# A change to a kernel

A Trainium2 kernel in raw Bass. Each change is traced through the code before it is run; then its result is given, and at the end why.

## The inputs

The reference program's inputs, by name, type and shape:

~~~text
x: float32 [4, 256, 256]
itok_BxS_13_99985: int32 [4, 256]
ctx_2048: float32 [4, 256, 256]
mask_BxSx4224_bf0: bool [4, 256, 528]
g_xattn: float32 [4]
g_ffn: float32 [4]
L0_ffn_router_w: float32 [64, 256]
L0_ffn_router_bias: float32 [64]
L0_ffn_gate_w: float32 [64, 64, 256]
L0_ffn_up_w: float32 [64, 64, 256]
L0_ffn_down_w: float32 [64, 256, 64]
L0_ffn_sh_gate_w: float32 [2, 256, 256]
L0_ffn_sh_up_w: float32 [2, 256, 256]
L0_ffn_sh_down_w: float32 [2, 256, 256]
L1_xattn_Wi: float32 [768, 16]
L1_xattn_bi: float32 [16]
L1_xattn_Wf: float32 [768, 16]
L1_xattn_bf: float32 [16]
L1_xattn_ln_scale: float32 [256]
L1_ffn_A: float32 [8, 64, 256]
L1_ffn_Bw: float32 [8, 256, 64]
L1_ffn_Wg: float32 [8, 256]
L2_xattn_wq: float32 [256, 256]
L2_xattn_wk: float32 [256, 256]
L2_xattn_wv: float32 [256, 256]
L2_xattn_wo: float32 [256, 256]
L2_ffn_w_gate: float32 [1024, 256]
L2_ffn_w_up: float32 [1024, 256]
L2_ffn_w_down: float32 [256, 1024]
L3_xattn_W_qkv: float32 [768, 256]
L3_xattn_W_o: float32 [256, 256]
L3_xattn_beta_q: float32 []
L3_xattn_beta_k: float32 []
L3_xattn_gate: float32 []
L3_xattn_log_tau: float32 []
L3_ffn_w1: float32 [1024, 256]
L3_ffn_w2: float32 [256, 1024]
~~~

## The kernel

This version passes the check below. Parts that the changes do not touch are left out, as marked.

~~~python
from contextlib import ExitStack
import concourse.bass as bass
from concourse import mybir
ALU = mybir.AluOpType
ACT = mybir.ActivationFunctionType
AX = mybir.AxisListType
F32 = mybir.dt.float32
BF16 = mybir.dt.bfloat16
F16 = mybir.dt.float16
I32 = mybir.dt.int32
U32 = mybir.dt.uint32
P = 128
B, S, D = 4, 256, 256
N = B * S
KD = D // P
TB = S // P
NT = N // P
E0, VOCAB = 4, 12500
PER = VOCAB // E0
E, K, F, CAP = 64, 4, 64, 32
SLOTS = E * CAP
ST = SLOTS // P
EP = P // CAP
SF = 512
NF = SF // P
NH, DH = 16, 16
# ... lines 27 to 31 left out
CLIP = 54
MAGIC = 12582912.0
FAR = 1048576.0
# ... lines 35 to 60 left out
def flamingo(nc, a, out):
    ctx = ExitStack()
    with ctx:
        def sb(name, shape, dt=F32):
            return ctx.enter_context(nc.sbuf_tensor(name, shape, dt))
        def sem(name):
            return ctx.enter_context(nc.semaphore(name))
        bank = [ctx.enter_context(nc.psum_tensor(f"bank{i}", [P, 512], F32)) for i in range(8)]
# ... lines 69 to 74 left out
        def pair(ap, n=TB):
            return ap.rearrange("p (j n) -> p j n", j=n)
        X = sb("X", [P, NT, D])
        HN = sb("HN", [P, NT, D])
        HT = sb("HT", [P, KD, N])
        CN = sb("CN", [P, NT, D])
# ... lines 81 to 84 left out
        onesb = sb("onesb", [P, P], BF16)
        before = sb("before", [P, P], BF16)
# ... lines 87 to 98 left out
        WK = sb("WK", [P, 4096])
        WK2 = sb("WK2", [P, 2048])
        SH = sb("SH", [P, 3072])
        ph = sb("ph", [P, 5120])
        def big_of(b, lo, hi):
            return ph[:, lo:hi] if b == B - 1 else big[:, 3072 * b + lo:3072 * b + hi]
        tokb = ar[:, 0:N].bitcast(I32)
        ge = ar[:, N:2 * N].bitcast(BF16).rearrange("p (i n) -> p i n", i=2)
        maskb = ar[:, 2 * N:4 * N].bitcast(BF16).rearrange("p (e n) -> p e n", e=E0)
        hm = [HM[:, 2048 * q:2048 * (q + 1)].rearrange("p (e k n) -> p e k n", e=E0, k=KD) for q in range(2)]
        gm = [WK[:, 2048 * q:2048 * (q + 1)].rearrange("p (e k n) -> p e k n", e=E0, k=KD) for q in range(2)]
        gz = [WK2[:, 1024 * q:1024 * q + 512] for q in range(2)]
        def logits(b):
            return bank[6][:, 0:TB * E] if b == 0 else bank[7][:, TB * E * (b - 1):TB * E * b]
        SG = pair(SH[:, 0:1024])
        SU = pair(SH[:, 1024:2048])
        SD = pair(SH[:, 2048:3072], NF)
        HS = pair(HM[:, 0:4096], NF)
# ... lines 117 to 143 stand in the diff
        slot = sb("slot", [P, NT, K], U32)
        SSL = pair(ph[:, 1536:2560], 2)
        xgt = [m[:, D * q:D * (q + 1)] for m in (ph[:, 2560:3584], WK[:, 2048:3072]) for q in range(4)]
        xgT = ph[:, 3584:4096].rearrange("p (q k n) -> p q k n", q=2, k=KD)
        sil = sb("sil", [P, 2, P])
        he = sb("he", [P, 2, 2, 2 * CAP])
        ye = pair(ph[:, 4096:5120], 4)
        G4 = [m.rearrange("p (k d) -> p k d", k=K) for m in (WK[:, 0:1024], WK[:, 1024:2048], ph[:, 0:1024], ph[:, 1024:2048])]
        RING = 6
        ew = [big[:, 1536 * q:1536 * (q + 1)] for q in range(RING)]
        egw = [pair(m[:, 0:512]) for m in ew]
        euw = [pair(m[:, 512:1024]) for m in ew]
        edw = [pair(m[:, 1024:1536]) for m in ew]
# ... lines 157 to 162 left out
        rows = pair(WK[:, 2048:4096], 8)
        IF = WK[:, 2048:2560]
        fgt = rows[:, 1, :]
        e1, lf, Fc = (rows[:, r, :] for r in range(2, 5))
        CG = WK[:, 2048 + 1280:2048 + 1792]
        cm, ga = rows[:, 5, :], rows[:, 6, :]
        nx = rows[:, 7, :]
        rest = big[:, 3072:3584]
        WU = big[:, 3584:3840]
        GC = ex[:].rearrange("p t e -> p (t e)")
# ... lines 173 to 178 left out
        V1 = HM[:, 0:NT * NH * 17].rearrange("p (t h c) -> p t h c", t=NT, c=17)
        VALUES = NT * NH * 17
# ... lines 181 to 185 left out
        heads_of = [ar[:, 0:TB * NH * 17], ph[:, 0:TB * NH * 17]]
        HR = [m.rearrange("p (j h c) -> p j h c", j=TB, c=17) for m in heads_of]
# ... lines 188 to 194 left out
        vmean = big[:, 5664:5664 + NT * NH]
# ... lines 196 to 201 left out
        JOBS = {0: ("turn", 1), 1: ("gates", 1), 3: ("state", 0), 5: ("turn", 2), 7: ("rows", 1), 8: ("turn", 3),
                9: ("gates", 2), 10: ("inter", 0), 12: ("state", 1), 13: ("heads", 0), 15: ("heads", 1),
                16: ("inter", 1), 17: ("rows", 2), 20: ("state", 2), 21: ("heads", 2), 23: ("heads", 3),
# ... lines 205 to 208 left out
        FIRST = [("turn", 0), ("gates", 0), ("rows", 0)]
        LAST = [("turn", B + 1), ("heads", 6), ("heads", 7)]
        ORDER = FIRST + [JOBS[at] for at in sorted(JOBS)] + LAST
# ... lines 212 to 230 left out
        HM1 = [pair(WK[:, 1024 * b:1024 * (b + 1)]) for b in range(B)]
# ... lines 232 to 236 left out
        cached = [ph[:, 3072:4096], ph[:, 4096:5120], big[:, 8192:9216], ph[:, 2048:3072]]
# ... lines 238 to 244 left out
        PT = [pair(WK[:, 1024 * b:1024 * (b + 1)], 4) for b in range(B)]
# ... lines 246 to 248 left out
        mix = sb("mix", [P, 4])
        alpha = sb("alpha", [P, 1])
        coef = sb("coef", [P, 1])
        cf2 = sb("cf2", [P, 1])
        SC = KT
        WR = VN
        EX3 = [pair(big_of(b, 1536, 2048)) for b in range(B)]
        P3 = [pair(big_of(b, 2048, 2560)) for b in range(B)]
        top3 = sb("top3", [P, B, TB, 8])
        RAW = [ar[:, 0:2048], ar[:, 2048:4096], big[:, 9216:11264], ar[:, 0:2048], ar[:, 2048:4096]]
        QWS = [m.bitcast(BF16) for m in (WK2[:, 0:1024], WK2[:, 1024:2048], big[:, 11264:12288], big[:, 9216:10240],
                                         big[:, 10240:11264])]
        QNAMES = ("q2g", "q2u", "q2d", "q3a", "q3b")
# ... lines 262 to 268 stand in the diff
        wrec = sb("wrec", [P, NQ])
        amax = sb("amax", [P, TB])
        sx = sb("sx", [P, NT])
        rq = sb("rq", [P, NT])
        fg = sb("fg", [P, NT, 2])
        XQT = HM[:, 1536:2560].bitcast(BF16).rearrange("p (b k n) -> p b k n", b=B, k=KD)
        am1 = sb("am1", [P, B])
        sh1 = sb("sh1", [P, B])
        rh1 = sb("rh1", [P, B])
        fy1 = sb("fy1", [P, B])
        H = [big_of(b, 0, 1024) for b in range(B)]
        GS = [big_of(b, 1024, 2048) for b in range(B)]
        HQT = [pair(big_of(b, 2560, 3072).bitcast(BF16), KI) for b in range(B)]
        names = ("s_vec s_const s_tanh s_lnvar s_lnrstd s_norm s_turned s_ht s_out s_xout "
                 "s_hm s_z s_silu s_gm s_y0 "
                 "s_lg s_nmax s_ex s_m s_count s_slot s_hsg s_ssl s_hs s_ysh s_xsh s_rows s_xgturned s_xgT "
# ... lines 285 to 300 left out
        GROUPS = {"x0": ["x0"], "x1": ["x1"], "x2": ["x2"], "x3": ["x3"], "g": ["g"], "tokb": ["tokb"],
                  "ctxT": ["ctxT"],
                  "router": ["router", "rbias"], "shared": ["sg", "su", "sd", "ctx"],
                  "small": ["wi", "wf", "lnsc", "mix", "lg"] + [f"{g}{b}" for g in ("bi", "bf") for b in range(B)],
# ... lines 305 to 312 left out
        def to_all(name, n):
            return a[name].rearrange("(o n) -> o n", o=1).broadcast_to([P, n])
        xd = a["x"].rearrange("(b j p) d -> b p j d", b=B, j=TB)
        DMAS = [("tokb", tokb, to_all("tok", N)),
                ("x0", X[:, 0:TB, :], xd[0]), ("g", gates8[:], to_all("g", 8)),
                ("x1", X[:, TB:2 * TB, :], xd[1]), ("ctxT", CT[:], rows_of("ctxT")),
                ("x2", X[:, 2 * TB:3 * TB, :], xd[2]), ("x3", X[:, 3 * TB:4 * TB, :], xd[3]),
                ("router", RW[:], rows_of("router")), ("rbias", rbias[:], to_all("router_bias", E)),
                ("sg", SG, rows_of("sg")), ("su", SU, rows_of("su")), ("sd", SD, rows_of("sd")),
                ("ctx", CN[:], rows_of("ctx"))]
        for g, (w, bi) in enumerate((("wi", "bi"), ("wf", "bf"))):
            DMAS.append((w, WIF[:, g, :, 0:NH], rows_of(w)))
            for b in range(B):
                DMAS.append((f"{bi}{b}", bif[32 * b:32 * b + NH, g:g + 1], a[bi].rearrange("(h o) -> h o", o=1)))
        DMAS += [("lnsc", lns[:], to_all("lnsc", D)), ("lg", LG[:], rows_of("lg")), ("mix", mix[:], to_all("mix", 4))]
# ... lines 328 to 343 left out
        def _(sp):
# ... lines 345 to 359 left out
            for w in range(PRE):
# ... lines 361 to 389 left out
            for v, (j, b) in enumerate(ends):
                sp.wait_ge(s["s_xout"], v + 1)
                sp.dma_start(od[TB * b + j], X[:, TB * b + j, :]).then_inc(s["s_out"], 16)
            sp.wait_ge(s["s_out"], 16 * NT)
        @block.gpsimd
        def _(pool):
            def ln_rstd(b, count):
                pool.wait_ge(s["s_lnvar"], count)
                pool.tensor_tensor(rstd[:, b, :], ve[:, b, :], neghalf[:, 0:TB], ALU.pow)\
                    .then_inc(s["s_lnrstd"], 1)
            def ln_rstds(l):
                for b in range(B):
                    ln_rstd(b, B * l + b + 1)
            pool.memset(zer[:], 0.0)
            pool.memset(WIF[:], 0.0)
            pool.memset(bif[:], 0.0).then_inc(s["s_wif0"], 1)
            pool.memset(identf[:], 0.0)
            pool.memset(onesf[:], 1.0)
# ... lines 408 to 419 stand in the diff
            pool.affine_select(out=bm[:], in_=bm[:], compare_op=ALU.is_ge, fill=0.0, base=0,
# ... lines 421 to 426 stand in the diff
            pool.affine_select(out=identf[:], in_=identf[:], compare_op=ALU.not_equal, fill=1.0, base=0,
                               pattern=[[-1, P]], channel_multiplier=1).then_inc(s["s_wif0"], 1)
            pool.wait_ge(s["s_wif0"], 3)
            pool.affine_select(out=bm[:], in_=bm[:], compare_op=ALU.is_ge, fill=0.0, base=DH - 1,
                               pattern=[[DH, NH // 2], [0, 17]], channel_multiplier=-1)
            pool.tensor_copy(identb[:], identf[:]).then_inc(s["s_const"], 1)
            ln_rstds(0)
            ln_rstds(1)
            def slots_in(t):
                if t >= 4:
                    pool.wait_ge(s_xg[t % 4], 16 * (t // 4))
                if t >= 8:
                    pool.wait_ge(s["s_xgturned"], t - 7)
# ... lines 440 to 443 left out
            pool.wait_ge(s["s_slot"], B + 1)
            for t in range(8):
                slots_in(t)
            def rounded(w):
                pool.wait_ge(s["s_wsc"], max(w - PRE + 2, 1))
# ... lines 449 to 452 left out
                pool.tensor_scalar(QWS[w], RAW[w], -MAGIC, 1.0, ALU.add, ALU.mult).then_inc(s["s_qw"], 1)
# ... lines 454 to 464 left out
            for t in range(NT):
# ... lines 466 to 472 left out
                for k in range(K):
                    pool.indirect_dma_start(out=G4[q][:, k, :], out_offset=None, in_=y_dram,
                                            in_offset=bass.IndirectOffsetOnAxis(slot[:, t, k:k + 1], 0),
# ... lines 476 to 483 left out
            def head_rows(b):
                pool.wait_ge(s["s_r16"], b + 1)
                pool.tensor_tensor(hh, HRJ[b % 2][:, :, 0:DH], rs.unsqueeze(2).broadcast_to([P, TB * NH, DH]), ALU.mult)\
                    .then_inc(s["s_hh"], 1)
                pool.wait_ge(s["s_hh"], 3 * b + 1)
                pool.tensor_tensor(pair(hhf), pair(hhf), lns[:].unsqueeze(1).broadcast_to([P, TB, D]), ALU.mult)\
                    .then_inc(s["s_hh"], 1)
                pool.wait_ge(s["s_hh"], 3 * b + 2)
                xs = X[:, TB * b:TB * (b + 1), :]
# ... lines 493 to 505 left out
        def _(dve):
# ... lines 507 to 511 left out
            def link(ins):
                dve.wait_ge(s["s_vec"], mark(ins))
            def xb(b):
                return X[:, TB * b:TB * (b + 1), :]
            def ln_stats(b):
                for j in range(TB):
                    last = dve.bn_stats(bnst[:, j, :], X[:, TB * b + j, :])
# ... lines 519 to 523 left out
            def ln_norm(b, count):
                dve.wait_ge(s["s_lnrstd"], count)
                for j in range(TB):
                    last = dve.tensor_scalar(HN[:, TB * b + j, :], X[:, TB * b + j, :], mv[:, b, j, 0:1],
# ... lines 528 to 531 left out
            dve.tensor_scalar(g1, tokb, float(PER), None, ALU.is_ge)
            dve.tensor_scalar(g2, tokb, float(2 * PER), None, ALU.is_ge)
            link(dve.tensor_scalar(maskb[:, 3, :], tokb, float(3 * PER), None, ALU.is_ge))
# ... lines 535 to 543 left out
            def masked(out_, in_, b):
                m = maskb[:, :, S * b:S * (b + 1)].unsqueeze(2).broadcast_to([P, E0, KD, S])
                i = in_.unsqueeze(1).broadcast_to([P, E0, KD, S])
# ... lines 547 to 565 left out
            for b in range(B + 1):
                if b < B:
                    masked_hidden(b)
                if b + 2 < B:
                    masked_in(b + 2)
                if b >= 1:
                    dve.wait_ge(s["s_y0"], b)
                    add_gated(b - 1, bank_b(b - 1)[:], 0)
                    ln_stats(b - 1)
                if b >= 2:
                    ln_norm(b - 2, 1 * B + b - 2 + 1)
            ln_norm(B - 1, 1 * B + B - 1 + 1)
            landed(dve, "router")
# ... lines 579 to 610 stand in the diff
                for j in range(TB):
                    last = dve.tensor_tensor(ohx[:, K * j:K * (j + 1), :], oh[:, t0 + j],
                                             ex[:, t0 + j, :].unsqueeze(1).broadcast_to([P, K, E]), ALU.mult)
                link(last)
                link(dve.tensor_reduce(wk4[:].rearrange("p j k -> p (j k)"), ohx, AX.X, ALU.add))
                link(dve.tensor_reduce(wsum[:], wk4[:], AX.X, ALU.add))
                link(dve.reciprocal(wsum[:], wsum[:]))
                for j in range(TB):
                    last = dve.tensor_scalar(W4[:, t0 + j, :], wk4[:, j, :], wsum[:, j:j + 1], tg[:, 4:5],
                                             ALU.mult, ALU.mult)
                link(last)
                link(dve.scalar_tensor_tensor(out=W4[:, t0:t1, :], in0=slotf[:, t0:t1, :], scalar=float(SLOTS),
                                              in1=W4[:, t0:t1, :], op0=ALU.is_lt, op1=ALU.mult))
            def places(b):
# ... lines 625 to 646 stand in the diff
                dve.tensor_tensor(HS[:, f, 512 * c:512 * (c + 1)], SSL[:, i % 2, :], bank[3 + q][:],
                                  ALU.mult).then_inc(s["s_hs"], 1)
            route(0)
# ... lines 650 to 655 stand in the diff
            dve.tensor_copy(rowid[:], bank[7][:, 384:384 + ST]).then_inc(s["s_slot"], 1)
            for i in range(B, 2 * NF):
                shared_hidden(i)
            landed(dve, "small")
            dve.tensor_tensor(WIF[:, :, KD:2 * KD, :], WIF[:, :, KD:2 * KD, :], WIF[:, :, 2 * KD:3 * KD, :], ALU.add)\
                .then_inc(s["s_wif"], 1)
            link(dve.tensor_scalar(lns[:], lns[:], tg[:, 1:2], None, ALU.mult))
            dve.wait_ge(s["s_const"], 1)
            dve.tensor_reduce(pm[:, 0:1], bm[:, 0::2, 0], AX.X, ALU.add)
            link(dve.tensor_reduce(pm[:, 1:2], bm[:, 1::2, 0], AX.X, ALU.add))
            link(dve.tensor_tensor(selc[:], identb[:, 0:NH], identb[:, 32:32 + NH], ALU.add))
            link(dve.tensor_tensor(selc[:], selc[:], identb[:, 64:64 + NH], ALU.add))
            dve.tensor_copy(sel[:], selc[:].unsqueeze(2).broadcast_to([P, NH, P])).then_inc(s["s_sel"], 1)
            def weight_scales(w0, w1):
                w = slice(w0, w1)
                link(dve.tensor_tensor(wsc[:, w], wt[:, 2 * w0:2 * w1:2], wt[:, 2 * w0 + 1:2 * w1:2], ALU.add))
                link(dve.tensor_scalar(wsc[:, w], wsc[:, w], 1.0 / (NI * D), 1e-5, ALU.mult, ALU.add))
                dve.reciprocal(wrec[:, w], wsc[:, w]).then_inc(s["s_wsc"], 1)
            def add_shared(b):
                dve.wait_ge(s["s_ysh"], b + 1)
                dve.scalar_tensor_tensor(out=xb(b), in0=pair(bank[6 + b % 2][:]), scalar=tg[:, 4:5], in1=xb(b),
                                         op0=ALU.mult, op1=ALU.add).then_inc(s["s_xsh"], 1)
            for t in range(ST):
                q = t % 2
                dve.wait_ge(s["s_esil"], t + 1)
                if t >= 2:
                    dve.wait_ge(s["s_ey"], t - 1)
                for h in range(2):
                    r = slice(F * h, F * (h + 1))
                    cols = slice(CAP * h, CAP * (h + 1))
# ... lines 686 to 691 stand in the diff
                    add_shared(t // (2 * TB) - 1)
                if t in SUMS_AT:
                    dve.wait_ge(s["s_xgT"], t + 1)
                    weight_scales(*SUMS_AT[t])
                if t >= ST - B:
                    n = t - (ST - B)
                    dve.memset(G4[n].rearrange("p k d -> p (k d)"), 0.0).then_inc(s["s_g0"], 1)
            add_shared(B - 1)
            def gathered(t):
                dve.wait_ge(s_gat[t % 4], 16 * K * (t // 4 + 1))
                for k in range(K):
                    last = dve.scalar_tensor_tensor(out=X[:, t, :], in0=G4[t % 4][:, k, :], scalar=W4[:, t, k:k + 1],
                                                    in1=X[:, t, :], op0=ALU.mult, op1=ALU.add)
                    if k < K - 1:
# ... lines 706 to 733 left out
            def centred_values():
# ... lines 735 to 737 left out
                link(dve.tensor_reduce(vmean, values, AX.X, ALU.add))
                dve.scalar_tensor_tensor(out=V1.rearrange("p t h c -> p (t h) c")[:, :, 0:DH],
                                         in0=vmean.unsqueeze(2).broadcast_to([P, NT * NH, DH]), scalar=-1.0 / DH,
                                         in1=values, op0=ALU.mult, op1=ALU.add).then_inc(s["s_v1"], 1)
            def weighted_values(b):
                dve.wait_ge(s["s_v1"], 1)
                dve.wait_ge(s["s_ones"], 1)
                dve.wait_ge(s["s_freea"], read_before(job("rows", min(b, 2)))[1])
                weights = ATN[:, 0, 32 * b:32 * b + NH].unsqueeze(2).broadcast_to([P, NH, 17])
                dve.tensor_tensor(pair(VP, NH), V1[:, TB * b], weights, ALU.mult).then_inc(s["s_vp"], 1)
            def block_states(b):
                dve.wait_ge(s["s_job"], job("state", b) + 1)
                half = NH // 2 * 17
                dve.tensor_tensor(pair(BD), pair(job_bank("state", b)[:, 0:2 * half]),
                                  bm[:].rearrange("p h c -> p (h c)").unsqueeze(1).broadcast_to([P, 2, half]),
                                  ALU.mult).then_inc(s["s_freev"], 1)
            def earlier_part(b):
                dve.wait_ge(s["s_job"], job("inter", b) + 1)
                weights = ATN[:, 1, 32 * b:32 * b + NH].unsqueeze(2).broadcast_to([P, NH, 17])
                dve.tensor_tensor(pair(T1[b % 2], NH), pair(job_bank("inter", b)[:, 0:NH * 17], NH), weights, ALU.mult)\
                    .then_inc(s["s_freev"], 1)
            def heads_sum(b):
# ... lines 760 to 763 left out
                sums = HR[b % 2][:, :, :, DH]
                link(dve.scalar_tensor_tensor(out=pair(ab[:]), in0=sums, scalar=-1.0, in1=sums, op0=ALU.mult,
# ... lines 766 to 769 left out
            def heads_var(b):
                rows_in = HRJ[b % 2][:, :, 0:DH]
                link(dve.tensor_tensor(sq, rows_in, rows_in, ALU.mult))
                link(dve.tensor_reduce(vs[:], sq, AX.X, ALU.add))
# ... lines 774 to 799 left out
            for i in range(4 * NO):
                o, g, b, at = i // 4, i % 4, i // 8, i % 8
# ... lines 802 to 844 left out
            def add_scaled(b, src):
                for j in range(TB):
                    t = TB * b + j
                    last = dve.scalar_tensor_tensor(out=X[:, t, :], in0=src[:, D * j:D * (j + 1)],
                                                    scalar=sum2[:, b, j:j + 1], in1=X[:, t, :], op0=ALU.mult,
                                                    op1=ALU.add)
                link(last)
            def quantise_tokens(b, f):
                t0, t1 = TB * b, TB * (b + 1)
                link(dve.tensor_reduce(amax[:], HN[:, t0:t1, :], AX.X, ALU.max, apply_absolute_value=True))
                if f == 0:
                    link(dve.tensor_scalar(sx[:, t0:t1], amax[:], 1.0 / 127.0, 1e-5, ALU.mult, ALU.add))
                else:
                    link(dve.tensor_scalar(sx[:, t0:t1], amax[:], 1e-5, 1.0 / 127.0, ALU.max, ALU.mult))
                for w in range(2 - f):
                    dve.tensor_scalar(fg[:, t0:t1, w], sx[:, t0:t1], wsc[:, 3 * f + w:3 * f + w + 1], None, ALU.mult)
                dve.reciprocal(rq[:, t0:t1], sx[:, t0:t1]).then_inc(s["s_qs"], 1)
            def hidden_scale(b, f):
                w = slice(b, b + 1)
                if f == 0:
                    link(dve.tensor_reduce(am1[:, w], H[b], AX.X, ALU.max, apply_absolute_value=True))
                    link(dve.tensor_scalar(sh1[:, w], am1[:, w], 1.0 / 127.0, 1e-5, ALU.mult, ALU.add))
                else:
                    link(dve.tensor_reduce(am1[:, w], GS[b], AX.X, ALU.max))
# ... lines 869 to 879 left out
            for step, b in PLAN["V"]:
# ... lines 881 to 884 left out
                if step == "route1":
                    dve.wait_ge(s["s_l1"], nth("T", ["route1"], step, b))
                    link(dve.tensor_copy(lg1[:, b], pair(bank_a(b)[:, 0:TB * E1])))
                    dve.tensor_reduce(nmax1[:, b], lg1[:, b], AX.X, ALU.max, negate=True)
# ... lines 889 to 892 left out
                    for j in range(TB):
                        last = dve.max_index(topi1[:, j, :], top1[:, j, :], lg1[:, b, j, :])
                    link(last)
                    link(dve.tensor_copy(pick1[:], topi1[:, :, 0]))
                    link(dve.tensor_tensor(MK[:, b], iota64[:, 0:E1].unsqueeze(1).broadcast_to([P, TB, E1]),
                                           pick1[:].unsqueeze(2).broadcast_to([P, TB, E1]), ALU.is_equal))
                if step == "low1":
# ... lines 900 to 902 left out
                    link(dve.tensor_tensor(MK[:, b], MK[:, b], sum1[:, b].unsqueeze(2).broadcast_to([P, TB, E1]),
                                           ALU.mult))
                    dve.wait_ge(s["s_ha"], nth("T", ["low1"], step, b))
                    for j in range(TB):
                        last = dve.tensor_tensor(pair(HM1[b][:, j, :], E1), pair(bank[2 * b + j][:], E1),
                                                 MK[:, b, j, :].unsqueeze(2).broadcast_to([P, E1, R1]), ALU.mult)
# ... lines 909 to 913 left out
                if step == "scores2":
                    dve.wait_ge(s["s_sc2"], nth("T", ["scores2"], step, b))
                    for j in range(TB):
                        last = dve.tensor_reduce(nmax2[:, b, j:j + 1], bank[2 * b + j][:], AX.X, ALU.max, negate=True)
# ... lines 918 to 942 left out
                if step in OUTS:
                    t = TB * b + step[1]
                    dve.wait_ge(s["s_yq"], nth("T", OUTS, step, b))
                    last = dve.scalar_tensor_tensor(out=X[:, t, :], in0=bank_b(b)[:, 0:D], scalar=fy1[:, b:b + 1],
                                                    in1=X[:, t, :], op0=ALU.mult, op1=ALU.add)
# ... lines 948 to 965 left out
                if step == "clip3":
# ... lines 967 to 978 left out
                    at = (CLIP - 1) % 8
                    for j in range(TB):
                        dve.wait_ge(s["s_vec"], done[j])
                        last = dve.scalar_tensor_tensor(out=P3[b][:, j, :], in0=SC[b][:, j, :],
                                                        scalar=top3[:, b, j, at:at + 1], in1=EX3[b][:, j, :],
                                                        op0=ALU.is_ge, op1=ALU.mult)
                    last.then_inc(s["s_p3"], 1)
                    dve.wait_ge(s["s_p3"], nth("V", ["clip3"], step, b))
                    link(dve.tensor_reduce(sum2[:, b], P3[b], AX.X, ALU.add))
# ... lines 988 to 994 left out
        def _(act):
# ... lines 996 to 998 left out
                act.wait_ge(s["s_turned"], u + 1)
                act.activation(HT[:, :, S * b:S * (b + 1)], pair(src[:]), ACT.Copy).then_inc(s["s_ht"], 1)
            landed(act, "g")
            act.activation(tg[:], gates8[:], ACT.Tanh).then_inc(s["s_tanh"], 1)
            for b in range(B):
                turned_copy(b, bank_a(b))
            for b in range(B):
                q = b % 2
                act.wait_ge(s["s_z"], b + 1)
                if b >= 2:
                    act.wait_ge(s["s_gm"], b - 1)
                act.activation(gz[q], bank_a(b)[:], ACT.Silu).then_inc(s["s_silu"], 1)
# ... lines 1011 to 1030 stand in the diff
                last = act.activation(junk[w][:, cols], RAW[w][:, cols], ACT.Abs,
# ... lines 1032 to 1040 stand in the diff
                    act.wait_ge(s["s_xgturned"], t + 1)
                    if t >= 2:
                        act.wait_ge(s["s_egu"], t - 1)
                    last = act.activation(xgT[:, q], pair(bank[q][:, 0:D]), ACT.Copy)
                    if t in SUMS_AT:
                        w0, w1 = SUMS_AT[t]
                        last = act.activation(wt[:, 2 * w0:2 * w1], bank[q][:, 400 + 2 * w0:400 + 2 * w1], ACT.Copy)
                    last.then_inc(s["s_xgT"], 1)
                if 1 <= t <= ST:
                    q = (t - 1) % 2
                    act.wait_ge(s["s_egu"], t)
                    if t >= 3:
                        act.wait_ge(s["s_he"], t - 2)
# ... lines 1054 to 1060 left out
                if t in ABS_AT:
                    magnitudes(*ABS_AT[t])
# ... lines 1063 to 1065 left out
            act.activation(mix[:, 3:4], mix[:, 3:4], ACT.Exp).then_inc(s["s_mixe"], 1)
# ... lines 1067 to 1069 left out
            for g in range(2):
                act.activation(GC[:, S * g:S * (g + 1)], bank[0][:, S * g:S * (g + 1)], ACT.Identity, bias=bif[:, g:g + 1])
# ... lines 1072 to 1074 left out
            for n, dst in enumerate([MKQ, WVO] + AC):
# ... lines 1076 to 1079 left out
            for h in range(2):
                magnitudes(4, h)
# ... lines 1082 to 1096 left out
            def log_rows(r):
# ... lines 1098 to 1101 left out
                act.activation(e1[p0:p1], e1[p0:p1], ACT.Exp, scale=-1.0).then_inc(s["s_e1"], 1)
                act.wait_ge(s["s_e1"], 2 * r + 2)
                act.activation(e1[p0:p1], e1[p0:p1], ACT.Ln, bias=1.0).then_inc(s["s_ln"], 1)
            def spread_rows(r):
                p0, p1 = PART[r]
                act.wait_ge(s["s_m1"], r + 1)
                act.activation(nx[p0:p1], Fc[p0:p1], ACT.Exp, scale=-1.0)
                act.activation(WU[p0:p1, 0:P], ga[p0:p1, 0:P], ACT.Exp, bias=nM[p0:p1])
                act.activation(WU[p0:p1, P:2 * P], cm[p0:p1, P:2 * P], ACT.Exp, scale=-1.0,
                               bias=cm[p0:p1, P - 1:P]).then_inc(s["s_nx"], 1)
# ... lines 1112 to 1116 left out
            def turned_rows(r):
                p0, p1 = PART[r]
                act.wait_ge(s["s_job"], job("rows", r) + 1)
                act.activation(ATN[:, :, p0:p1], pair(job_bank("rows", r)[:], 4)[:, :, 0:p1 - p0], ACT.Copy)\
                    .then_inc(s["s_freea"], 1)
            def decays(i):
# ... lines 1123 to 1125 left out
                act.activation(dcs[:, i % 2, :], bank[4 + i % 2][:], ACT.Exp).then_inc(s["s_dexp"], 1)
# ... lines 1127 to 1129 left out
            def heads_turned(b, t):
                act.wait_ge(s["s_job"], job("heads", TB * b + t) + 1)
                if b == 1:
                    act.wait_ge(s["s_gx"], NT)
# ... lines 1134 to 1144 left out
            for i in range(4 * NO):
                o, b, at = i // 4, i // 8, i % 8
# ... lines 1147 to 1168 left out
            for step, b in PLAN["S"]:
                if step in TURNS:
                    turned_copy(2 * B + nth("T", TURNS, step, b) - 1, bank_b(b) if step == "turn1" else bank_a(b), b)
                if step == "route1":
                    act.wait_ge(s["s_nm1"], nth("V", ["route1"], step, b))
                    for j in range(TB):
                        last = act.activation(ex1[:, b, j, :], lg1[:, b, j, :], ACT.Exp, bias=nmax1[:, b, j:j + 1],
# ... lines 1176 to 1188 left out
                if step == "scores2":
                    act.wait_ge(s["s_nm2"], nth("V", ["scores2"], step, b))
                    for j in range(TB):
                        last = act.activation(PR[b][:, j, :], bank[2 * b + j][:], ACT.Exp, bias=nmax2[:, b, j:j + 1],
# ... lines 1193 to 1198 left out
                if step in QUANTS:
                    act.wait_ge(s["s_qs"], nth("V", QUANTS, step, b))
                    for t in range(TB * b, TB * (b + 1)):
                        last = act.activation(HN[:, t, :], HN[:, t, :], ACT.Identity, bias=magic[:, 0:1],
                                              scale=rq[:, t:t + 1])
                    last.then_inc(s["s_xf"], 1)
                if step in QTURNS:
                    act.wait_ge(s["s_qt"], nth("T", QTURNS, step, b))
                    act.activation(XQT[:, b], pair(bank_a(b)[:]), ACT.Identity, bias=magic[:, 1:2])\
# ... lines 1208 to 1221 left out
                if step in ROUNDS:
# ... lines 1223 to 1225 left out
                    act.activation(H[b], H[b], ACT.Identity, bias=magic[:, 0:1], scale=rh1[:, b:b + 1])\
                        .then_inc(s["s_hr"], 1)
                if step in HTURNS:
                    for h in range(2):
                        act.wait_ge(s["s_hqt"], 2 * nth("T", HTURNS, step, b) - 1 + h)
                        last = act.activation(HQT[b][:, 4 * h:4 * h + 4, :], pair(bank[2 * b + h][:], 4), ACT.Identity,
                                              bias=magic[:, 1:2])
# ... lines 1233 to 1240 left out
                if step == "clip3":
                    act.wait_ge(s["s_m3"], nth("V", ["scores3"], "scores3", b))
                    act.activation(EX3[b], SC[b], ACT.Exp).then_inc(s["s_ex3"], 1)
# ... lines 1244 to 1250 left out
        def _(pe):
# ... lines 1252 to 1292 left out
            for b in range(B):
                pe.wait_ge(s["s_ht"], B + b + 1)
                for j in range(TB):
                    for k in range(KD):
                        last = pe.matmul(logits(b)[:, E * j:E * (j + 1)], tokens(b, j, k), RW[:, k, :],
                                         start=(k == 0), stop=(k == KD - 1))
                if b in (0, B - 1):
                    last.then_inc(s["s_lg"], 1)
            landed(pe, "shared")
            def shared_in(i):
                c, f, q = i // NF, i % NF, i % 3
                if i >= 3:
                    pe.wait_ge(s["s_hs"], i - 2)
                for w, bk in ((SG, 0), (SU, 3)):
                    for k in range(KD):
                        last = pe.matmul(bank[bk + q][:], w[:, k, P * f:P * (f + 1)],
                                         HT[:, k, 512 * c:512 * (c + 1)], start=(k == 0), stop=(k == KD - 1))
                last.then_inc(s["s_hsg"], 1)
            def counts(b):
                pe.wait_ge(s["s_m"], b + 1)
# ... lines 1313 to 1321 stand in the diff
                for t in range(TB * b, TB * (b + 1)):
                    for k in range(K):
                        for q in range(EP):
                            last = pe.matmul(bank[7][CAP * q:CAP * (q + 1), 384:384 + ST],
                                             ohn[:, t, CAP * k:CAP * (k + 1)], oh[:, t, k, q::EP],
                                             start=(t + k == 0), stop=(t == NT - 1 and k == K - 1),
# ... lines 1328 to 1346 stand in the diff
            def experts_turn(t):
                q = t % 2
                pe.wait_ge(s_xg[t % 4], 16 * (t // 4 + 1))
                if t >= 2:
                    pe.wait_ge(s["s_xgT"], t - 1)
                for k in range(KD):
                    last = pe.transpose(bank[q][:, P * k:P * (k + 1)], xgt[t % 8][:, P * k:P * (k + 1)], identf[:])
                if t in SUMS_AT:
                    w0, w1 = SUMS_AT[t]
                    pe.wait_ge(s["s_asum"], w1)
                    last = pe.matmul(bank[q][:, 400 + 2 * w0:400 + 2 * w1], onesf[:], asum[:, 2 * w0:2 * w1],
                                     start=True, stop=True)
                last.then_inc(s["s_xgturned"], 1)
            def experts_in(t):
# ... lines 1361 to 1365 left out
                for w, at in ((egw[t % RING], 0), (euw[t % RING], P)):
                    for i in range(2):
                        for k in range(KD):
                            last = pe.matmul(bank[2 + q][:, at + 64 * i:at + 64 * (i + 1)],
# ... lines 1370 to 1381 left out
            def shared_out(t):
# ... lines 1383 to 1385 left out
                for f in range(NF // 2 * (t % 2), NF // 2 * (t % 2 + 1)):
                    last = pe.matmul(bank[6 + b % 2][:, D * j:D * (j + 1)],
                                     HS[:, f, S * b + P * j:S * b + P * (j + 1)], SD[:, f, :],
                                     start=(f == 0), stop=(f == NF - 1))
                if (t + 1) % (2 * TB) == 0:
                    last.then_inc(s["s_ysh"], 1)
            pe.wait_ge(s["s_hs"], 2 * NF)
# ... lines 1393 to 1400 left out
            def context_gates():
                for g in range(2):
                    for kt in range(KD):
                        for b in range(B):
                            last = pe.matmul(bank[0][32 * b:32 * (b + 1), S * g:S * (g + 1)], WIF[:, g, KD + kt, :],
                                             CT[:, kt, S * b:S * (b + 1)], start=(kt == 0), stop=(kt == KD - 1),
                                             skip_group_check=True)
# ... lines 1408 to 1423 left out
            def token_gates(r):
                dst = job_free("gates", r)
                pe.wait_ge(s["s_htc"], ROWB[r][-1] + 1)
                for g in range(2):
                    for k in range(KD):
                        for b in ROWB[r]:
                            last = pe.matmul(dst[32 * b:32 * (b + 1), S * g:S * (g + 1)], WIF[:, g, k, :],
                                             HT[:, k, S * b:S * (b + 1)], start=(k == 0), stop=(k == KD - 1),
                                             skip_group_check=True)
# ... lines 1433 to 1436 left out
            def rows_turn(r):
                p0, p1 = PART[r]
                dst = job_free("rows", r)
                pe.wait_ge(s["s_nx"], r + 1)
                for i, row in enumerate((WU[:, 0:P], WU[:, P:2 * P], nx[:, 0:P], nx[:, P:2 * P])):
                    last = pe.transpose(dst[:, P * i:P * i + p1 - p0], row[p0:p1], identf[p0:p1, p0:p1])
                last.then_inc(s["s_job"], 1)
            def exponents(i):
# ... lines 1445 to 1451 left out
                pe.matmul(dst[:], identb[:], future[:, 0:P].unsqueeze(1).broadcast_to([P, 4, P]), start=True, stop=True)
                for par in range(2):
                    pe.matmul(view[:, :, par, :], nsel[0:96, h + par, :], CMP[0:96, b, 0:S], start=False, stop=True,
                              skip_group_check=True)
                for t in range(TB):
                    last = pe.matmul(dst[:, S * t:S * (t + 1)], CMP[0:96, b, S + P * t:S + P * (t + 1)],
                                     sel[0:96, h:h + 2, :], start=False, stop=True, skip_group_check=True)
                last.then_inc(s["s_exps"], 1)
            def scores(i):
# ... lines 1461 to 1465 left out
                for t in range(TB):
                    for g in gs:
                        r = slice(32 * g, 32 * (g + 1))
# ... lines 1469 to 1473 left out
            def values(o, pg):
# ... lines 1475 to 1478 left out
                for t in range(TB):
                    for j in range(4):
                        h = 8 * k + 4 * pg + j
                        at = S * pg + P * t
                        last = pe.matmul(bank[6][32 * j:32 * (j + 1), at:at + P],
                                         HM[:, 17 * (NH * (TB * b + t) + h):17 * (NH * (TB * b + t) + h) + 32],
                                         pair(cs[:, 2 * pg + j // 2, :], 4)[:, 2 * t + j % 2, :], start=True, stop=True,
                                         skip_group_check=True)
# ... lines 1487 to 1541 left out
            for i in range(4 * NO):
                o, g, b, at = i // 4, i % 4, i // 8, i % 8
# ... lines 1544 to 1560 left out
                if kind == "rows":
# ... lines 1562 to 1570 left out
            for step, b in PLAN["T"]:
# ... lines 1572 to 1647 left out
                if step in INS:
# ... lines 1649 to 1658 left out
                    for dst, (w, n) in zip((bank_a(b), bank_b(b)), pairs):
                        for k in range(KD):
                            last = pe.matmul(dst[:], XQT[:, b, k, P * step[1]:P * (step[1] + 1)],
                                             QWS[w][:, NI * k + 512 * n:NI * k + 512 * (n + 1)],
# ... lines 1663 to 1671 left out
                if step in OUTS:
                    w = 2 if step[0] == "out2" else 4
                    pe.wait_ge(s["s_hqc"], nth("S", HTURNS, ("turn" + step[0][-1], step[1]), b))
                    for f in range(KI):
                        last = pe.matmul(bank_b(b)[:, 0:D], HQT[b][:, f, :], QWS[w][:, D * f:D * (f + 1)],
# ... lines 1677 to 1713 left out
def kernel(**inputs):
# ... lines 1715 to 1722 left out
    arrays = {
# ... lines 1724 to 1736 left out
        "lg": turned(i["L1_ffn_Wg"]),
# ... lines 1738 to 1751 left out
~~~

## The check

Each version is built for the chip and then run in the instruction-level simulator with its race detector on. The run must end, and the outputs must be finite and agree with the reference within bounds. A version can fail by a data race, a semaphore race, a deadlock, NaN or inf, wrong values, a read of memory that it has not written, or a refusal by the build. The simulator fills memory that was never written with NaN and refuses most reads of bytes that still belong to an earlier tile.

## Change 1, to the kernel above

~~~diff
--- before.py
+++ after.py
@@ -117,27 +117,24 @@
         RW = sb("RW", [P, KD, E])
         rbias = sb("rbias", [P, E])
         iota64 = sb("iota64", [P, E])
-        eoff = sb("eoff", [P, E])
         zer = sb("zer", [P, D])
-        lg = WK2[:, 512:1024].rearrange("p (b j e) -> p b j e", b=B, j=TB)
-        lgb = sb("lgb", [P, TB, E])
+        lg = WK2[:, 512:1024].rearrange("p (t e) -> p t e", e=E)
+        lgb = WK2[:, 0:512].rearrange("p (t e) -> p t e", e=E)
         top = sb("top", [P, TB, 8])
         topi = sb("topi", [P, TB, 8], U32)
-        pick = sb("pick", [P, 2, TB, K])
-        nmax = sb("nmax", [P, B, TB])
+        pick = sb("pick", [P, NT, K])
+        nmax = sb("nmax", [P, NT])
         ex = sb("ex", [P, NT, E])
         oh = ph[:, 0:1024].bitcast(BF16).rearrange("p (t k e) -> p t k e", t=NT, k=K)
         ohx = pair(ph[:, 1024:1536], TB * K)
-        chosen = sb("chosen", [P, NT, E], BF16)
-        earlier = sb("earlier", [P, NT + 1, E], BF16)
+        upto = sb("upto", [P, P], BF16)
         wk4 = sb("wk4", [P, TB, K])
         wsum = sb("wsum", [P, TB])
         W4 = sb("W4", [P, NT, K])
-        val = sb("val", [P, TB, E])
-        far = lgb
         slotf = sb("slotf", [P, NT, K])
         tokn = sb("tokn", [P, NT])
-        rank = sb("rank", [P, TB, K])
+        rank = sb("rank", [P, NT, K])
+        far = sb("far", [P, NT, K])
         rowid = sb("rowid", [P, ST], U32)
         ohn = WK[:, 2048:2560].bitcast(F16).rearrange("p (t n) -> p t n", t=NT)
         ohr = WK[:, 2560:2688].bitcast(F16).rearrange("p (i n) -> p i n", n=CAP)
@@ -262,7 +259,7 @@
         PRE = 3
         ABS_AT = {8: (3, 0), 9: (3, 1)}
         SUMS_AT = {1: (0, PRE), 12: (3, 4)}
-        junk = QWS[0:PRE] + [m.bitcast(BF16) for m in (WK[:, 1024:2048], WK[:, 3072:4096])]
+        junk = [ph[:, 4096:5120].bitcast(BF16)] + QWS[1:PRE] + [m.bitcast(BF16) for m in (WK[:, 1024:2048], WK[:, 3072:4096])]
         wt = sb("wt", [P, NW])
         asum = sb("asum", [P, NW])
         wsc = sb("wsc", [P, NQ])
@@ -408,12 +405,10 @@
             pool.memset(onesb[:], 1.0)
             pool.memset(future[:], 0.0)
             pool.memset(he[:], 0.0)
-            pool.memset(earlier[:, 0, :], 0.0)
             pool.memset(magic[:, 0:1], MAGIC)
             pool.memset(magic[:, 1:2], -MAGIC)
             pool.iota(iota64[:], [[1, E]], base=0, channel_multiplier=0, allow_small_or_imprecise_dtypes=True)
             pool.iota(tokn[:], [[P, NT]], base=0, channel_multiplier=1, allow_small_or_imprecise_dtypes=True)
-            pool.iota(eoff[:], [[CAP, E]], base=0, channel_multiplier=0, allow_small_or_imprecise_dtypes=True)
             pool.memset(bm[:], DH ** -0.5)
             pool.memset(neghalf[:], -0.5).then_inc(s["s_wif0"], 1)
             pool.wait_ge(s["s_wif0"], 2)
@@ -421,6 +416,8 @@
                                pattern=[[-DH, NH // 2], [0, 17]], channel_multiplier=1)
             pool.affine_select(out=before[:], in_=onesb[:], compare_op=ALU.is_gt, fill=0.0, base=0,
                                pattern=[[1, P]], channel_multiplier=-1)
+            pool.affine_select(out=upto[:], in_=onesb[:], compare_op=ALU.is_ge, fill=0.0, base=0,
+                               pattern=[[-1, P]], channel_multiplier=1)
             for c in range(2):
                 pool.affine_select(out=future[:, P * c:P * (c + 1)], in_=future[:, P * c:P * (c + 1)],
                                    compare_op=ALU.is_ge, fill=NEG, base=0, pattern=[[1, P]], channel_multiplier=-1)
@@ -579,32 +576,26 @@
             def route(b):
                 t0, t1 = TB * b, TB * (b + 1)
                 dve.wait_ge(s["s_lg"], min(b, 1) + 1)
-                q = b % 2
-                if b == 0:
-                    link(dve.tensor_copy(lg[:, 0], pair(logits(0))))
-                if b == 1:
-                    link(dve.tensor_copy(WK2[:, 640:1024], bank[7][:, 0:384]))
-                dve.tensor_tensor(lgb[:], lg[:, b], rbias[:].unsqueeze(1).broadcast_to([P, TB, E]), ALU.add)
-                link(dve.tensor_reduce(nmax[:, b], lg[:, b], AX.X, ALU.max, negate=True))
+                if b <= 1:
+                    rows = slice(0, TB) if b == 0 else slice(TB, NT)
+                    flat = WK2[:, 512 + E * rows.start:512 + E * rows.stop]
+                    link(dve.tensor_copy(flat, bank[6][:, 0:TB * E] if b == 0 else bank[7][:, 0:(NT - TB) * E]))
+                    link(dve.tensor_tensor(lgb[:, rows, :], lg[:, rows, :],
+                                           rbias[:].unsqueeze(1).broadcast_to([P, rows.stop - rows.start, E]), ALU.add))
                 for j in range(TB):
-                    last = dve.max(top[:, j, :], lgb[:, j, :])
-                last.then_inc(s["s_nmax"], 1)
-                dve.wait_ge(s["s_nmax"], b + 1)
+                    last = dve.max(top[:, j, :], lgb[:, t0 + j, :])
+                link(last)
                 for j in range(TB):
-                    last = dve.max_index(topi[:, j, :], top[:, j, :], lgb[:, j, :])
+                    last = dve.max_index(topi[:, j, :], top[:, j, :], lgb[:, t0 + j, :])
                 link(last)
-                link(dve.tensor_copy(pick[:, q], topi[:, :, 0:K]))
+                link(dve.tensor_copy(pick[:, t0:t1, :], topi[:, :, 0:K]))
                 for j in range(TB):
                     last = dve.tensor_tensor(oh[:, t0 + j], iota64[:].unsqueeze(1).broadcast_to([P, K, E]),
-                                             pick[:, q, j, :].unsqueeze(2).broadcast_to([P, K, E]), ALU.is_equal)
-                link(last)
-                with nc.allow_low_precision(reason="sums of at most 4 zeros and ones"):
-                    link(dve.tensor_reduce(chosen[:, t0:t1, :], oh[:, t0:t1].rearrange("p j k e -> p j e k"),
-                                           AX.X, ALU.add))
-                link(dve.tensor_tensor(earlier[:, t0 + 1, :], earlier[:, t0, :], chosen[:, t0, :], ALU.add))
-                dve.tensor_tensor(earlier[:, t0 + 2, :], earlier[:, t0 + 1, :], chosen[:, t0 + 1, :], ALU.add)\
-                    .then_inc(s["s_m"], 1)
+                                             pick[:, t0 + j, :].unsqueeze(2).broadcast_to([P, K, E]), ALU.is_equal)
+                last.then_inc(s["s_m"], 1)
                 dve.wait_ge(s["s_m"], b + 1)
+            def largest_logits():
+                dve.tensor_reduce(nmax[:], lg, AX.X, ALU.max, negate=True).then_inc(s["s_nmax"], 1)
             def pick_weights(b):
                 t0, t1 = TB * b, TB * (b + 1)
                 dve.wait_ge(s["s_ex"], b + 1)
@@ -625,22 +616,23 @@
                 t0, t1 = TB * b, TB * (b + 1)
                 dve.wait_ge(s["s_count"], b + 1)
                 cnt = pair(bank[6][:, 0:TB * E])
-                dve.tensor_scalar(far[:], cnt, float(CAP), FAR, ALU.is_ge, ALU.mult)
-                link(dve.tensor_tensor(val[:], cnt, eoff[:].unsqueeze(1).broadcast_to([P, TB, E]), ALU.add))
-                link(dve.tensor_tensor(val[:], val[:], far[:], ALU.add))
                 for j in range(TB):
                     last = dve.tensor_tensor(ohx[:, K * j:K * (j + 1), :], oh[:, t0 + j],
-                                             val[:, j, :].unsqueeze(1).broadcast_to([P, K, E]), ALU.mult)
+                                             cnt[:, j, :].unsqueeze(1).broadcast_to([P, K, E]), ALU.mult)
                 link(last)
-                link(dve.tensor_reduce(slotf[:, t0:t1, :].rearrange("p j k -> p (j k)"), ohx, AX.X, ALU.add))
-                link(dve.scalar_tensor_tensor(out=rank[:], in0=pick[:, b % 2], scalar=-float(CAP),
-                                              in1=slotf[:, t0:t1, :], op0=ALU.mult, op1=ALU.add))
-                ranks = rank[:].rearrange("p j k -> p (j k)").unsqueeze(2).broadcast_to([P, TB * K, CAP])
+                link(dve.tensor_reduce(rank[:, t0:t1, :].rearrange("p j k -> p (j k)"), ohx, AX.X, ALU.add))
+                ranks = rank[:, t0:t1, :].rearrange("p j k -> p (j k)").unsqueeze(2).broadcast_to([P, TB * K, CAP])
                 link(dve.tensor_tensor(ohr, iota64[:, 0:CAP].unsqueeze(1).broadcast_to([P, TB * K, CAP]), ranks,
                                        ALU.is_equal))
-                link(dve.tensor_tensor(ohn[:, t0:t1, :], ohr.rearrange("p (j k) n -> p j (k n)", j=TB),
-                                       tokn[:, t0:t1].unsqueeze(2).broadcast_to([P, TB, K * CAP]), ALU.mult))
-                dve.tensor_copy(slot[:, t0:t1, :], slotf[:, t0:t1, :]).then_inc(s["s_slot"], 1)
+                dve.tensor_tensor(ohn[:, t0:t1, :], ohr.rearrange("p (j k) n -> p j (k n)", j=TB),
+                                  tokn[:, t0:t1].unsqueeze(2).broadcast_to([P, TB, K * CAP]), ALU.mult)\
+                    .then_inc(s["s_slot"], 1)
+            def slots():
+                link(dve.tensor_scalar(far[:], rank[:], float(CAP), FAR, ALU.is_ge, ALU.mult))
+                link(dve.scalar_tensor_tensor(out=slotf[:], in0=pick[:], scalar=float(CAP), in1=rank[:], op0=ALU.mult,
+                                              op1=ALU.add))
+                link(dve.tensor_tensor(slotf[:], slotf[:], far[:], ALU.add))
+                link(dve.tensor_copy(slot[:], slotf[:]))
             def shared_hidden(i):
                 c, f, q = i // NF, i % NF, i % 3
                 dve.wait_ge(s["s_ssl"], i + 1)
@@ -650,6 +642,8 @@
             for b in range(B):
                 if b + 1 < B:
                     route(b + 1)
+                if b == 0:
+                    largest_logits()
                 places(b)
                 shared_hidden(b)
             dve.wait_ge(s["s_count"], B + 1)
@@ -686,6 +680,8 @@
                     last = dve.tensor_tensor(he[r, q, :, cols], pair(sil[:, q, :])[r, :, cols],
                                              pair(bank[2 + q][:, P:2 * P])[r, :, cols], ALU.mult)
                 last.then_inc(s["s_he"], 1)
+                if t == 0:
+                    slots()
                 if t < B:
                     pick_weights(t)
                 if t % (2 * TB) == 0 and t > 0:
@@ -1011,20 +1007,15 @@
             for b in range(B):
                 turned_copy(B + b, bank[b])
             def route_exp(b):
-                act.wait_ge(s["s_nmax"], b + 1)
-                for j in range(TB):
-                    last = act.activation(ex[:, TB * b + j, :], lg[:, b, j, :], ACT.Exp, bias=nmax[:, b, j:j + 1])
+                act.wait_ge(s["s_nmax"], 1)
+                for t in range(TB * b, TB * (b + 1)):
+                    last = act.activation(ex[:, t, :], lg[:, t, :], ACT.Exp, bias=nmax[:, t:t + 1])
                 last.then_inc(s["s_ex"], 1)
             def shared_silu(i):
                 act.wait_ge(s["s_hsg"], i + 1)
                 if i >= 2:
                     act.wait_ge(s["s_hs"], i - 1)
                 act.activation(SSL[:, i % 2, :], bank[i % 3][:], ACT.Silu).then_inc(s["s_ssl"], 1)
-            for i in range(2 * NF):
-                shared_silu(i)
-                if i == B:
-                    for b in range(B):
-                        route_exp(b)
             def magnitudes(w, h):
                 landed(act, QNAMES[w])
                 cols = slice(NI * h, NI * (h + 1))
@@ -1032,9 +1023,14 @@
                                       accum_out=asum[:, 2 * w + h:2 * w + h + 1])
                 if h == 1:
                     last.then_inc(s["s_asum"], 1)
-            for w in range(PRE):
-                for h in range(2):
-                    magnitudes(w, h)
+            for i in range(2 * NF):
+                shared_silu(i)
+                if i < PRE:
+                    for h in range(2):
+                        magnitudes(i, h)
+                if i == B:
+                    for b in range(B):
+                        route_exp(b)
             for t in range(ST + 2):
                 if t < ST:
                     q = t % 2
@@ -1313,9 +1309,16 @@
                 if b >= 1:
                     pe.wait_ge(s["s_slot"], b)
                 for j in range(TB):
-                    c = bank[6][:, E * j:E * (j + 1)]
-                    pe.matmul(c, before[:], chosen[:, TB * b + j, :], start=True, stop=False)
-                    last = pe.matmul(c, onesb[:], earlier[:, TB * b + j, :], start=False, stop=True)
+                    t = TB * b + j
+                    parts = [(before, t)]
+                    if t >= 1:
+                        parts.append((onesb, t - 1))
+                    if b >= 1:
+                        parts.append((upto, t - TB))
+                    for n, (mask, u) in enumerate(parts):
+                        for k in range(K):
+                            last = pe.matmul(bank[6][:, E * j:E * (j + 1)], mask[:], oh[:, u, k, :],
+                                             start=(b + n + k == 0), stop=True, skip_group_check=True)
                 last.then_inc(s["s_count"], 1)
             def slot_rows(b):
                 pe.wait_ge(s["s_slot"], b + 1)
@@ -1328,19 +1331,19 @@
                                              skip_group_check=True)
                 if b == B - 1:
                     last.then_inc(s["s_count"], 1)
+            shared_in(0)
             counts(0)
-            shared_in(0)
+            shared_in(1)
             counts(1)
-            shared_in(1)
             slot_rows(0)
             shared_in(2)
             counts(2)
+            slot_rows(1)
             shared_in(3)
-            slot_rows(1)
             shared_in(4)
             counts(3)
+            slot_rows(2)
             shared_in(5)
-            slot_rows(2)
             slot_rows(3)
             shared_in(6)
             shared_in(7)
~~~

### Trace

**Step 1. The hunks in order.**
- Allocation: `eoff`, `chosen`, `earlier` and `val` go. `lgb` moves to `WK2[:, 0:512]`, and `lg` is viewed by tile. `pick`, `nmax`, `rank` and `far` cover all 8 tiles. `upto` [128,128] BF16 is new.
- `junk[0]` moves from `QWS[0]` (`WK2[:, 0:1024]`) to `ph[:, 4096:5120]`.
- Pool: the `earlier` memset and the `eoff` iota go. An affine_select for `upto` is added.
- `route`: lg and lgb are filled at b=0 and b=1. `s_m` now rides on the `oh` write. `largest_logits` gives one `s_nmax`.
- `places`: ranks come from the counts in bank 6, and `s_slot` rides on `ohn`. `slots()` computes `slot` later, at expert step t=0.
- ACT: `route_exp` waits for `s_nmax` 1, and magnitudes are interleaved with the silus.
- PE `counts`: bank 6 now accumulates across b, from `oh` with `before`, `onesb` and `upto`. The order of shared_in, counts and slot_rows changes.

**Step 2. Masks.** `before` keeps column i − p > 0, so output row i sums tokens p < i. `upto` keeps p − i >= 0, so row i sums p >= i. The two are complements. Their sum over one tile gives the tile's total on every row. All masks and `oh` are BF16 holding 0 or 1, with fp32 accumulation, so the counts are exact.

**Step 3. Intended sum.** At b=0, j=0 (tile 0) the count is before·oh0. At b=1, j=0 (tile 2) the parts are before·oh2, ones·oh1 and upto·oh0. Added to the old content before·oh0, this gives before·oh2 + all oh1 + all oh0, which is right. At b=1, j=1 (tile 3) the old content is before·oh1 + ones·oh0, and before·oh3, ones·oh2 and upto·oh1 are added. That is right as well. The plan therefore needs both column ranges, 0:64 and 64:128, to keep content and written-bits from b=0 to b=1.

**Step 4. Do the start flags keep that?** The flag is `start=(b + n + k == 0)`, with j outside it. The b=0 issue order is:
- j=0, n=0, k=0: start=True on columns 0:64. k=1..3 accumulate there.
- j=1, n=0, k=0: b+n+k is 0 again, so start=True on columns 64:128. k=1..3 and the four ones·oh0 matmuls follow with False.

The Trainium skill's PSUM page states that a first matmul clears the written-bits of the whole 2 KiB bank on the quadrants it writes, whichever columns it addresses, and leaves the data. The second start therefore clears the bits of columns 0:64, while their data stays before·oh0. `places(0)` reads correct data, since a clear leaves bytes alone.

**Step 5. The next trip.** For `counts(1)`, j=0, the first matmul is `before` with oh[2, k=0], start=False. Columns 0:64 have clear bits, so it overwrites and sets them. The term before·oh0 is lost, and the remaining eleven matmuls accumulate. Tile 2 gets before·oh2 + all oh1 + upto·oh0. Row i is short by the number of tile-0 tokens before i that chose that expert. For j=1 the bits were set at b=0 after the last start, so tile 3 is right.

**Step 6. Does something restore the bits between?** shared_in writes banks 0 to 5. slot_rows writes bank 7. DVE only reads bank 6. No printed line between `counts(0)` and `counts(1)` writes bank 6. `skip_group_check=True` sets no bit. The loss persists: tiles 4 and 6 accumulate on the short base and carry the same deficit.

**Step 7. Consequence.** In 128 rows, 512 picks spread over 64 experts average 8 per expert, so late rows of tile 2 get ranks about 8 too small. These ranks collide with ranks handed out in tile 1 or earlier in tile 2. `ohr` and `ohn` then place two tokens in one slot, and slot_rows sums their numbers, for example 200 + 300 = row 500. Experts read the wrong token and several tokens gather the same result. Values are finite and wrong. Could a sum reach 1024 or more? Tile 3 with tile 4, say 480 + 600, might, if that expert still has room under CAP=32. The gather's bounds operands in slots_in are left out, so this stays possible only.

**Step 8. Semaphores and order.** `s_m` rises once per route, 4 in all. `s_slot` rises 4 times in places plus once for rowid, which is the B+1 Pool awaits. `counts(1)` needs `s_slot` 1, and `places(0)` runs after route(1) and needs only `s_count` 1. `slot_rows(1)` needs `places(1)`, whose count came from `counts(1)`. DVE reaches it past `shared_hidden(0)`, which needs `s_ssl` 1 from shared_in(0). shared_in(4) needs `s_hs` 2, from `shared_hidden(1)` fed by shared_in(1). `counts(3)` needs `places(2)`, fed by `counts(2)`. No cycle appears.

**Step 9. Bank conflicts.** `counts(b)` waits for `s_slot` >= b, and the `ohn` write that raises it follows the linked multiply that read bank 6. `counts(0)` awaits `s_m` 1, after bank 6's logits were copied under link. Bank 7's copy in route(1) precedes `places(0)`, and `slot_rows(0)` awaits `s_slot` 1. Closed.

**Step 10. Moved bytes.** lgb in `WK2[:, 0:512]` overlays gz[0], whose gated product DVE consumed earlier. Pool's rounding of weight 0 into `WK2[:, 0:1024]` awaits `s_wsc`, which follows DVE's t=1 step. That needs ACT's `s_xgT`, issued after route_exp; each silu and exp result had its own signal. `junk[0]` overlays ye, first needed only after `s_he`, which depends on later ACT work. Earlier uses of `ph[:, 4096:5120]` and the raw-weight waits are on omitted lines.

**Step 11. `slot`.** It is read by the Pool gathers at the end. `slots()` links each of its ops, and the G4 memsets with `s_g0` come later on DVE. The gather's own wait is omitted. `pick`, `rank` and `far` all have shape [P,8,4], so the operands match. Each `places` multiply has one PSUM input, which is legal.

**Step 12. Forecast.** The repeated start flag at b=0, j=1 is certain on every schedule: it erases the bits of columns 0:64, and counts for tiles 2, 4 and 6 come out short. No wait or later matmul repairs it. Wrong routing, finite and beyond the bounds, is the expected first failure. An out-of-range gathered row is a lesser possibility.

Verdict before the run: it gives wrong values (chance of passing: 10 in 100).

### Result

The version produced NaN or inf.

~~~text
NonfiniteError: bank0 has 1536 nan elements, 4.6875%
~~~

## Trying a fix

Steps 4 to 7 found the fault. The 1536 NaN elements are 4.6875% of 32768, likely ACT's read of `bank[q][:, 0:D]`: six gathered rows of 256. Three or more colliding token numbers can exceed 1023, likely leaving their `xgt` rows unwritten.

~~~diff
--- before.py
+++ after.py
@@ -1319,5 +1319,5 @@
                         for k in range(K):
                             last = pe.matmul(bank[6][:, E * j:E * (j + 1)], mask[:], oh[:, u, k, :],
-                                             start=(b + n + k == 0), stop=True, skip_group_check=True)
+                                             start=(b + j + n + k == 0), stop=True, skip_group_check=True)
                 last.then_inc(s["s_count"], 1)
             def slot_rows(b):
~~~

One start now opens bank 6 for all four trips. It clears both column ranges, so the first matmul for j=1 overwrites stale logits and later ones add. Tiles 2, 4 and 6 keep their base, and slots under CAP become unique. The patch adds no instruction, wait or byte. The remaining risk is a fault hidden behind the NaN, such as the move of `junk[0]` or a left-out wait on `slot`. Chance of passing: 87 in 100.

The patched version passed the check.

The pass confirms that the repeated start in bank 6 led to the NaN. That missing gather rows carried it stays likely, since the gather's bounds are on left-out lines. "Three or more colliding token numbers" is too strict: two tokens of tile 4 sum to at least 1025. The patch cures the fault, adds no order and keeps the whole change; the patched version was not run on a chip.

## Why change 1 failed

The rule comes from the Trainium skill's PSUM page: a start flag clears the written-bits of the whole bank on the quadrants written, and a later matmul overwrites where a bit is clear. Before the change each column range finished its sum before the next range's start, and nothing was carried from one b to the next. A chip would be harmed too, since that page gives the same clearing as measured on trn2, with wrong numbers and no error; not run.

The trace in hindsight. Steps 2 to 6 hold: they reach the real cause, and the patched version's pass bears it out. Step 7 went wrong. It declared "Values are finite and wrong" and left a sum of 1024 or more as "possible only", on one pair, "tile 3 with tile 4".

The printed code shows more. `tokn` counts to 1023, and tile 4 begins at 512, so any two of its tokens in one slot pass the range. The missing count grows with the row, so ranks can repeat inside tile 4 when an expert was picked in tile 0 between two of its rows. With an average of 32 earlier picks per expert by then, against `CAP` 32, less popular experts likely still had room.

Given the check's NaN fill of unwritten memory, a gather row that fetches nothing likely leads to NaN at the expert transposes, well before any output is compared. Step 12 repeated the ranking of step 7 and set the out-of-range row last.

To carry over. When a PSUM accumulation is split over column ranges of one bank, check that no start flag is issued in a bank and quadrant while another column range there still has matmuls to add to its sum. Where the ranges carry their sums onward together, as here, only the first matmul issued there may start. If the faulty counts become gather indices, work out the largest index they can form before forecasting finite wrong values.
